# A change to a kernel

A Trainium2 kernel in raw Bass. Each change is traced through the code before it is run; then its result is given, and at the end why.

## The inputs

From the reference program:

~~~python
kernel_name = 'mk_dlrm_tower_d1_rec_r8_f6beb6'
~~~

The reference program's inputs, by name, type and shape:

~~~text
dense_ctx: float32 [2048, 16]
ids: int32 [2048, 40]
tbl_0: float32 [1250, 32]
tbl_1: float32 [1250, 32]
tbl_2: float32 [1000, 32]
tbl_3: float32 [1000, 32]
tbl_4: float32 [125000, 32]
tbl_5: float32 [125000, 32]
tbl_6: float32 [1250, 32]
tbl_7: float32 [12500, 32]
tbl_8: float32 [12500, 32]
tbl_9: float32 [125000, 32]
tbl_10: float32 [1000, 32]
tbl_11: float32 [1000, 32]
tbl_12: float32 [125000, 32]
tbl_13: float32 [1250, 32]
tbl_14: float32 [1000, 32]
tbl_15: float32 [1250, 32]
tbl_16: float32 [12500, 32]
tbl_17: float32 [1000, 32]
tbl_18: float32 [1250, 32]
tbl_19: float32 [1000, 32]
tbl_20: float32 [12500, 32]
tbl_21: float32 [1000, 32]
tbl_22: float32 [12500, 32]
tbl_23: float32 [1250, 32]
tbl_24: float32 [1000, 32]
tbl_25: float32 [12500, 32]
tbl_26: float32 [12500, 32]
tbl_27: float32 [1000, 32]
tbl_28: float32 [125000, 32]
tbl_29: float32 [12500, 32]
tbl_30: float32 [1000, 32]
tbl_31: float32 [1000, 32]
tbl_32: float32 [12500, 32]
tbl_33: float32 [12500, 32]
tbl_34: float32 [1000, 32]
tbl_35: float32 [1000, 32]
tbl_36: float32 [1250, 32]
tbl_37: float32 [125000, 32]
tbl_38: float32 [12500, 32]
tbl_39: float32 [12500, 32]
W_top1: float32 [32, 512]
b_top1: float32 [512]
W_top2: float32 [512, 256]
b_top2: float32 [256]
W_top3: float32 [256, 1]
L0_rec_W: float32 [780, 32, 32]
L0_rec_dense_w: float32 [780, 16]
L0_rec_dense_b: float32 [16]
L0_rec_gamma: float32 [16]
L0_rec_beta: float32 [16]
~~~

## The kernel

This version passes the check below. Lines that stand in the diff are not repeated here, as marked.

~~~python
import concourse.bass as bass
from concourse import mybir
from contextlib import ExitStack
F32 = mybir.dt.float32
F32R = mybir.dt.float32r
I32 = mybir.dt.int32
ALU = mybir.AluOpType
ACT = mybir.ActivationFunctionType
P = 128
# ... lines 10 to 86 stand in the diff
    H1, H2 = w2.shape
    M1, M2 = H1 // P, H2 // P
    C = w1.shape[0]
    assert BLOCKS >= 4 and BLOCKS % 2 == 0 and M1 == 4 and M2 == 2
    with ExitStack() as ctx:
        def sb(name, shape, dt=F32):
            return ctx.enter_context(nc.sbuf_tensor(name, shape, dt))
# ... lines 94 to 119 stand in the diff
        a2 = a1[:, 0:M2, :]
        y_sb = sb("y_sb", [1, BS])
# ... lines 122 to 133 stand in the diff
        dense_in = sem("dense_in")
        params_in = sem("params_in")
        ids_in = [sem(f"ids_in{s}") for s in range(2)]
        context_in = [sem(f"context_in{s}") for s in range(2)]
        gathered = [sem(f"gathered{g}") for g in range(GROUPS)]
        high_weights = sem("high_weights")
        low_weights = sem("low_weights")
        constants = sem("constants")
# ... lines 142 to 162 stand in the diff
                self.k, self.half, self.parity, self.first, self.last = k, half, parity, first, last
            def before(self):
                return Step(self.k - 1, self.half - (1 - self.parity), 1 - self.parity)
            def after(self):
                return Step(self.k + 1, self.half + self.parity, 1 - self.parity)
        def each_block(engine, emit):
            emit(Step(0, 0, 0, first=True))
            with engine.Fori(0, BLOCKS // 2 - 1) as i:
                emit(Step(2 * i + 1, i, 1))
                emit(Step(2 * i + 2, i + 1, 0))
            emit(Step(BLOCKS - 1, BLOCKS // 2 - 1, 1, last=True))
        ACT_STEPS = 9
        NORM_STEPS = 3
        @block.sync
        def _(sp):
            for piece in range(PIECES):
                s = piece % STAGES
                if piece >= STAGES:
                    sp.wait_ge(high_weights, piece - STAGES + 1)
                    sp.wait_ge(low_weights, piece - STAGES + 1)
                for copy in range(2):
                    sp.dma_start(staging[s][copy * E:(copy + 1) * E, :],
                                 w_units[:, piece * PIECE:(piece + 1) * PIECE]).then_inc(weights_in[s], 16)
        @block.gpsimd
        def _(pool):
            pool.memset(identity[:], 0.0).then_inc(constants, 1)
# ... lines 189 to 237 stand in the diff
                act.dma_start(ids_sb[:, b.parity, :, :],
                              ids[bass.ds(b.k * BS, BS), :].rearrange("(t p) f -> p t f", p=P)
                              ).then_inc(ids_in[b.parity], 16)
            def load_context(b):
                act.dma_start(z_cat[D:C, b.parity, :], ctx_t[:, bass.ds(b.k * BS, BS)]
# ... lines 243 to 255 stand in the diff
            act.dma_start(b1_sb[:, :], b1).then_inc(params_in, 16)
            act.dma_start(b2_sb[:, :], b2).then_inc(params_in, 16)
            def split_high(b, g):
                act.wait_ge(gathered[g], BT * GROUP * 16 * (b.k + 1))
                if not b.first or g >= XS_RING:
# ... lines 261 to 274 stand in the diff
                        last = act.activation(slot[half * 64:(half + 1) * 64, :, odd, :],
# ... lines 276 to 293 stand in the diff
                    act.activation(sq_sb[:, :], mlp_ps[0:D, 0, :], ACT.Square).then_inc(mlp_act, 1)
                    act.activation(hc_sb[:, :], mlp_ps[0:D, 0, :], ACT.Copy).then_inc(mlp_act, 1)
                elif stage == "variance":
                    act.activation(std_sb[:, :], mlp_ps[0:D, 0, :], ACT.Sqrt, bias=eps_sb[:, :]
                                   ).then_inc(mlp_act, 1)
                elif stage in ("up_low", "up_high"):
                    for m in range(2):
                        c = 2 * (stage == "up_high") + m
                        act.activation(a1[:, c, :], mlp_ps[:, m, :], ACT.Relu, bias=b1_sb[:, c:c + 1]
                                       ).then_inc(mlp_act, 1)
                elif stage == "middle_3":
                    for m in range(2):
                        last = act.activation(a2[:, m, :], mlp_ps[:, m, :], ACT.Relu,
                                              bias=b2_sb[:, m:m + 1])
                    last.then_inc(mlp_act, 1)
                elif stage == "out":
                    act.activation(y_sb[:, :], mlp_ps[0:1, 0, :], ACT.Copy).then_inc(mlp_act, 1)
                    act.wait_ge(mlp_act, done + ACT_STEPS)
                    act.dma_start(out[bass.ds(b.k * BS, BS), :].rearrange("b o -> o b"), y_sb[:, :]
# ... lines 313 to 360 stand in the diff
                dve.wait_ge(high_weights, piece + 1)
# ... lines 362 to 404 stand in the diff
                dve.wait_ge(normed, NORM_STEPS * b.k + 1)
                dve.tensor_tensor(rstd_sb[:, :], hc_sb[:, :], rstd_sb[:, :], ALU.mult).then_inc(normed, 1)
                dve.wait_ge(normed, NORM_STEPS * b.k + 2)
                dve.tensor_scalar(z_cat[0:D, b.parity, :], rstd_sb[:, :], gamma_sb[:, :], beta_sb[:, :],
# ... lines 409 to 428 stand in the diff
                if not b.first or g >= 1:
                    pe.wait_ge(movers_ready, seq)
                for pair in range(2):
                    for t in range(BT):
                        last = pe.matmul(
                            mover_ps[:, pair, t * P:(t + 1) * P],
                            x_split[:, g % XS_RING, t, 2 * pair:2 * pair + 2, :, :].rearrange("p f h e -> p (f h e)"),
                            identity_r[:, :], start=True, stop=True)
# ... lines 437 to 485 stand in the diff
                if stage == "center":
                    pe.wait_ge(h_copied, b.k + 1)
                elif stage == "variance":
                    pe.wait_ge(mlp_act, done + 2)
            def mlp(b, stage):
                done = ACT_STEPS * b.k
                if stage == "center":
                    last = pe.matmul(mlp_ps[0:D, 0, :], centering[:, :], h_sb[:, :], start=True, stop=True)
                elif stage == "variance":
                    last = pe.matmul(mlp_ps[0:D, 0, :], averaging[:, :], sq_sb[:, :], start=True, stop=True)
                elif stage in ("up_low", "up_high"):
                    if stage == "up_low":
                        pe.wait_ge(mlp_act, done + 3)
                        pe.wait_ge(normed, NORM_STEPS * (b.k + 1))
                        pe.wait_ge(context_in[b.parity], 16 * (b.half + 1))
                    else:
                        pe.wait_ge(mlp_act, done + 5)
                    for m in range(2):
                        c = 2 * (stage == "up_high") + m
                        last = pe.matmul(mlp_ps[:, m, :], w1_sb[:, c * P:(c + 1) * P], z_cat[:, b.parity, :],
                                         start=True, stop=True)
                elif stage != "out":
                    quarter = int(stage[-1])
                    if quarter == 0:
                        pe.wait_ge(mlp_act, done + 7)
                    m = quarter // 2
                    for c in range(quarter % 2 * 2, quarter % 2 * 2 + 2):
                        last = pe.matmul(mlp_ps[:, m, :], w2_sb[:, c, m * P:(m + 1) * P], a1[:, c, :],
                                         start=(c == 0), stop=(c == M1 - 1))
                else:
                    pe.wait_ge(mlp_act, done + 8)
                    for c in range(M2):
# ... lines 518 to 552 stand in the diff
    import numpy as np
    pair = {}
    for i in range(FIELDS):
# ... lines 556 to 577 stand in the diff
def kernel(**inputs):
# ... lines 579 to 590 stand in the diff
    arrays = {name: np.ascontiguousarray(a) for name, a in arrays.items()}
    nc = bacc.Bacc("TRN2", target_bir_lowering=False, num_devices=1)
    aps = {name: nc.dram_tensor(f"in_{name}", a.shape, mybir.dt.from_np(a.dtype), kind="ExternalInput").ap()
           for name, a in arrays.items()}
    out = nc.dram_tensor("out", (arrays["ids"].shape[0], 1), F32, kind="ExternalOutput").ap()
    tables = [aps.pop(f"tbl_{f}") for f in range(FIELDS)]
    interaction_tower(nc, tables=tables, out=out, **aps)
    result = run_bass_kernel_spmd(nc, [{f"in_{name}": a for name, a in arrays.items()}], core_ids=[0])
    return result.results[0]["out"]
~~~

## The check

Each version is built for the chip and then run in the instruction-level simulator with its race detector on. The run must end, and the outputs must be finite and agree with the reference within bounds. A version can fail by a data race, a semaphore race, a deadlock, NaN or inf, wrong values, a read of memory that it has not written, or a refusal by the build. The simulator fills memory that was never written with NaN and refuses most reads of bytes that still belong to an earlier tile.

## Change 1, to the kernel above

~~~diff
--- before.py
+++ after.py
@@ -10,77 +10,54 @@
 FIELDS = 40
 E = 32
 GROUP = 4
-OCTET = 8
 GROUPS = FIELDS // GROUP
-OCTETS = FIELDS // OCTET
 D = 16
+QUADS = 4
 LN_EPS = 1e-3
 BS = 256
 BT = BS // P
-def units_of(j):
-    octet, r = divmod(j, OCTET)
-    own = [] if r == 0 else [("S", octet)] if r <= GROUP else [("D", octet)]
-    return [("D", o) for o in range(octet)] + own
-SIZE = {"S": 1, "D": 2}
 def plan():
-    tiles, left = [], []
-    for j in range(FIELDS):
-        work = units_of(j)
-        while len(work) >= 2:
-            tiles.append([(j, *w) for w in work[:2]])
-            work = work[2:]
-        if work and left and left[0][1:] != (*work[0],):
-            tiles.append(left)
-            left = []
-        left += [(j, *w) for w in work]
-        full = 2 if j < GROUP + 1 or left and left[0][1] == "D" else 4
-        if left and (len(left) == full or j in (OCTET - 1, OCTET)):
-            tiles.append(left)
-            left = []
-    return tiles + [left] * bool(left)
+    tiles = []
+    for g in range(GROUPS):
+        left = []
+        for j in range(GROUP * g, GROUP * (g + 1)):
+            n = g + (j > GROUP * g)
+            tiles += [[(j, w, TILE_UNITS)] for w in range(0, n - n % TILE_UNITS, TILE_UNITS)]
+            if n % TILE_UNITS:
+                seg = (j, n - n % TILE_UNITS, n % TILE_UNITS)
+                if left and (left[-1][1:] != seg[1:] or (len(left) + 1) * seg[2] > TILE_UNITS):
+                    tiles.append(left)
+                    left = []
+                left = left + [seg]
+        tiles += [left] * bool(left)
+    return tiles
+TILE_UNITS = 4
 TILES = plan()
 NT = len(TILES)
-TILE_UNITS = 4
 RING = 3
-assert NT % 2 == 1 and NT % RING == 0
-STEP_OF = [max(seg[0] for seg in tile) for tile in TILES]
-assert STEP_OF == sorted(STEP_OF)
-TILES_BEFORE = [sum(t < j for t in STEP_OF) for j in range(FIELDS + 1)]
-GROUP_USED = [1 + max(i for i, tile in enumerate(TILES) if any(seg[0] // GROUP == g for seg in tile))
-              for g in range(GROUPS)]
-DIRECT_FROM, DIRECT_EVERY = 28, 8
-def doubles_in(i):
-    return sum(kind == "D" for _, kind, _ in TILES[i])
-def is_added(i):
-    return doubles_in(i) > 0 and not (i >= DIRECT_FROM and i % DIRECT_EVERY == 0)
-SUMS_BEFORE = [sum(is_added(i) for i in range(n)) for n in range(NT + 1)]
-NSUM = SUMS_BEFORE[NT]
-SEGMENTS = [seg for tile in TILES for seg in tile]
-UNIT_AT, SEGMENT_AT = {}, {}
-for seg in SEGMENTS:
-    UNIT_AT[seg] = sum(SIZE[other[1]] for other in SEGMENT_AT)
-    SEGMENT_AT[seg] = len(SEGMENT_AT)
-UNITS = sum(SIZE[seg[1]] for seg in SEGMENTS)
-SINGLE_AT = {seg: n for n, seg in enumerate(seg for seg in SEGMENTS if seg[1] == "S")}
-DOUBLE_AT = {seg: n for n, seg in enumerate(seg for seg in SEGMENTS if seg[1] == "D")}
-SINGLES, DOUBLES = len(SINGLE_AT), len(DOUBLE_AT)
-WINDOW_UNITS = 3 * OCTETS
-def window_at(kind, octet):
-    return 3 * octet + (kind == "D")
+assert NT % 2 == 0 and NT % RING == 0
+TILES_BEFORE = [sum(tile[0][0] < GROUP * g for tile in TILES) for g in range(GROUPS + 1)]
+GROUP_OF = [tile[0][0] // GROUP for tile in TILES]
+UNITS_IN = [sum(seg[2] for seg in tile) for tile in TILES]
+UNITS_BEFORE = [sum(UNITS_IN[:i]) for i in range(NT + 1)]
+UNITS = UNITS_BEFORE[NT]
 PIECES = 21
 PIECE = UNITS // PIECES * P
 assert UNITS % PIECES == 0
-FRONT_AT = [38, 0, 5] + [GROUP * g - 3 for g in range(3, GROUPS)]
-SPLIT_FIRST = {3: 8, 4: 12, 5: 16, 6: 20, 7: 24, 8: 28, 9: 31}
-SPLIT_FIRST_NEXT = {0: 35, 1: 37, 2: 38, 3: 39}
-SPLIT = {4: 3, 5: 10, 6: 16, 7: 21, 8: 25, 9: 29}
-SPLIT_NEXT = {0: 30, 1: 33, 2: 35, 3: 37}
-MLP_AT = {24: "center", 25: "variance", 27: "up_low", 28: "up_high", 29: "middle_0", 30: "middle_1",
-          31: "middle_2", 32: "middle_3", 34: "out"}
-MLP_NORM_AT = 26
-MLP_STAGES = len(MLP_AT)
+CONTRACT_LAG = 3
+def inside(g, share):
+    return TILES_BEFORE[g] + int(share * (TILES_BEFORE[g + 1] - TILES_BEFORE[g] - 1))
+SPLIT_AFTER = {inside(g, 0.3): (g + 1) % GROUPS for g in range(GROUPS)}
+FRONT_AFTER = {inside(g, 0.6): (g + 1) % GROUPS for g in range(GROUPS)}
+FIRST_SPLIT_PIECE = 6
+COPY_H_AFTER = CONTRACT_LAG - 1
+MLP_AFTER = {20: "center", 23: "variance", 28: "up_low", 30: "up_high", 33: "middle_0", 34: "middle_1",
+             36: "middle_2", 37: "middle_3", 41: "out"}
+MLP_NORM_AFTER = 25
+STORED_AFTER = 55
+MLP_STAGES = len(MLP_AFTER)
 XS_RING = 5
-def interaction_tower(nc, ids, tables, w_units, dw_doubles, dw_singles, dense_b, gamma, beta, ctx_t,
+def interaction_tower(nc, ids, tables, w_units, dw, dense_b, gamma, beta, ctx_t,
                       w1, b1, w2, b2, w3, out):
     B = ids.shape[0]
     BLOCKS = B // BS
@@ -94,26 +71,25 @@
         def sem(name):
             return ctx.enter_context(nc.semaphore(name))
         w_split = sb("w_split", [P, UNITS * P], F32R)
-        dwd = sb("dwd", [P, DOUBLES, D])
-        dws = sb("dws", [P, SINGLES, D])
-        windows = sb("windows", [P, 2, WINDOW_UNITS, BS])
+        dw_sb = sb("dw_sb", [P, UNITS, D])
+        windows = sb("windows", [P, 2, GROUPS, BS])
         movers = sb("movers", [P, 2, GROUP, BS], F32R)
-        x_nat = sb("x_nat", [P, OCTETS, BT, OCTET * E])
+        x_nat = sb("x_nat", [P, GROUPS, BT, GROUP * E])
         x_split = sb("x_split", [P, XS_RING, BT, GROUP, 2, E], F32R)
         products = sb("products", [P, RING, TILE_UNITS, BS])
-        sums = sb("sums", [P, RING, 2, BS])
         ids_sb = sb("ids_sb", [P, 2, BT, FIELDS], I32)
         identity = sb("identity", [P, P])
         identity_r = sb("identity_r", [P, P], F32R)
-        centering = sb("centering", [D, D])
+        centering = sb("centering", [P, D])
         averaging = sb("averaging", [D, D])
-        db_sb, gamma_sb, beta_sb = sb("db_sb", [D, 1]), sb("gamma_sb", [D, 1]), sb("beta_sb", [D, 1])
+        db_sb, gamma_sb, beta_sb = sb("db_sb", [P, 1]), sb("gamma_sb", [D, 1]), sb("beta_sb", [D, 1])
         w1_sb = sb("w1_sb", [C, H1])
         w2_sb = sb("w2_sb", [P, M1, H2])
         w3_sb = sb("w3_sb", [P, M2])
         b1_sb, b2_sb = sb("b1_sb", [P, M1]), sb("b2_sb", [P, M2])
-        h_sb, hc_sb, sq_sb = sb("h_sb", [D, BS]), sb("hc_sb", [D, BS]), sb("sq_sb", [D, BS])
-        std_sb, rstd_sb = h_sb, sq_sb
+        h_sb = sb("h_sb", [P, BS])
+        hc_sb, sq_sb, std_sb = sb("hc_sb", [D, BS]), sb("sq_sb", [D, BS]), sb("std_sb", [D, BS])
+        rstd_sb = sq_sb
         eps_sb = sb("eps_sb", [D, 1])
         z_cat = sb("z_cat", [C, 2, BS])
         a1 = sb("a1", [P, M1, BS])
@@ -122,12 +98,12 @@
         flats = [windows[0:64, 1, :, :].rearrange("p u b -> p (u b)"),
                  products[0:64, :, :, :].rearrange("p r u b -> p (r u b)")]
         staging = [flat[:, s * PIECE:(s + 1) * PIECE]
-                   for flat, size in zip(flats, (WINDOW_UNITS * BS, RING * TILE_UNITS * BS))
+                   for flat, size in zip(flats, (GROUPS * BS, RING * TILE_UNITS * BS))
                    for s in range(size // PIECE)]
         STAGES = len(staging)
         t_ps = ctx.enter_context(nc.psum_tensor("t_ps", [P, 2, TILE_UNITS, BS], F32))
         mover_ps = ctx.enter_context(nc.psum_tensor("mover_ps", [P, 2, BS], F32))
-        window_ps = ctx.enter_context(nc.psum_tensor("window_ps", [P, 2, BS], F32))
+        window_ps = ctx.enter_context(nc.psum_tensor("window_ps", [P, 2 * BS], F32))
         h_ps = ctx.enter_context(nc.psum_tensor("h_ps", [P, 2 * BS], F32))
         mlp_ps = ctx.enter_context(nc.psum_tensor("mlp_ps", [P, 2, BS], F32))
         weights_in = [sem(f"weights_in{s}") for s in range(len(staging))]
@@ -142,21 +118,19 @@
         identity_rounded = sem("identity_rounded")
         high_split = sem("high_split")
         low_split = sem("low_split")
+        h_cleared = sem("h_cleared")
         movers_transposed = sem("movers_transposed")
         windows_transposed = sem("windows_transposed")
         movers_ready = sem("movers_ready")
         windows_ready = sem("windows_ready")
         t_ready = sem("t_ready")
         multiplied = sem("multiplied")
-        added = sem("added")
         contracted = sem("contracted")
         h_copied = sem("h_copied")
         mlp_mm = sem("mlp_mm")
         mlp_act = sem("mlp_act")
         normed = sem("normed")
         out_done = sem("out_done")
-        def rows_of(g):
-            return x_nat[:, g // 2, :, g % 2 * GROUP * E:(g % 2 + 1) * GROUP * E]
         block = ctx.enter_context(nc.Block())
         class Step:
             def __init__(self, k, half, parity, first=False, last=False):
@@ -189,49 +163,39 @@
             pool.memset(centering[:], -1.0 / D).then_inc(constants, 1)
             pool.memset(averaging[:], 1.0 / D).then_inc(constants, 1)
             pool.memset(eps_sb[:], LN_EPS).then_inc(constants, 1)
-            pool.wait_ge(constants, 4)
-            pool.affine_select(out=identity[:], in_=identity[:], compare_op=ALU.not_equal, fill=1.0, base=0,
-                               pattern=[[-1, P]], channel_multiplier=1).then_inc(constants, 1)
-            pool.affine_select(out=centering[:], in_=centering[:], compare_op=ALU.not_equal,
-                               fill=1.0 - 1.0 / D, base=0, pattern=[[-1, D]], channel_multiplier=1
-                               ).then_inc(constants, 1)
-            def wait_for_slot(b, g):
+            to_be_read = [pool.alloc_register(f"to_be_read{s}") for s in range(2)]
+            pool.reg_mov(to_be_read[0], 1)
+            def finish_constants():
+                pool.wait_ge(constants, 4)
+                pool.affine_select(out=identity[:], in_=identity[:], compare_op=ALU.not_equal, fill=1.0,
+                                   base=0, pattern=[[-1, P]], channel_multiplier=1).then_inc(constants, 1)
+                for q in range(QUADS):
+                    pool.affine_select(out=centering[:], in_=centering[:], compare_op=ALU.not_equal,
+                                       fill=1.0 - 1.0 / D, base=-32 * q, pattern=[[-1, D]],
+                                       channel_multiplier=1).then_inc(constants, 1)
+                    pool.wait_ge(constants, 6 + q)
+            def gather(b, g):
                 if g == 0:
                     pool.wait_ge(ids_in[b.parity], 16 * (b.half + 1))
                 if not b.first:
-                    pool.wait_ge(high_split, GROUPS * (b.k - 1) + g + 1)
-                    pool.wait_ge(low_split, GROUPS * (b.k - 1) + g + 1)
-                    pool.wait_ge(windows_transposed, GROUPS * (b.k - 1) + (g | 1) + 1)
-            def gather(b, g):
+                    count = GROUPS * (b.k - 1) + g + 1 if b.last else to_be_read[g % 2]
+                    pool.wait_ge(low_split, count)
+                    pool.wait_ge(windows_transposed, count)
+                    if not b.last:
+                        pool.reg_add(to_be_read[(g + 1) % 2], to_be_read[g % 2], 1)
                 for t in range(BT):
                     for f in range(GROUP):
                         field = GROUP * g + f
                         pool.indirect_dma_start(
-                            rows_of(g)[:, t, f * E:(f + 1) * E], None, tables[field][:, :],
+                            x_nat[:, g, t, f * E:(f + 1) * E], None, tables[field][:, :],
                             bass.IndirectOffsetOnAxis(ap=ids_sb[:, b.parity, t, field:field + 1], axis=0)
                         ).then_inc(gathered[g], 16)
-            def split_low(b, g):
-                seq = GROUPS * b.k + g
-                pool.wait_ge(gathered[g], BT * GROUP * 16 * (b.k + 1))
-                pool.wait_ge(high_split, seq + 1)
-                xs = x_split[:, g % XS_RING, :, :, :, :]
-                pool.tensor_tensor(xs[:, :, :, 1, :],
-                                   rows_of(g).rearrange("p t (f e) -> p t f e", e=E),
-                                   xs[:, :, :, 0, :].bitcast(F32),
-                                   ALU.subtract).then_inc(low_split, 1)
-            LAG = 2
             def emit(b):
                 for g in range(GROUPS):
-                    wait_for_slot(b, g)
-                    if g >= LAG:
-                        split_low(b, g - LAG)
-                    elif not b.first:
-                        split_low(b.before(), g - LAG + GROUPS)
                     gather(b, g)
+                    if b.first and g == 0:
+                        finish_constants()
             each_block(pool, emit)
-            final = Step(BLOCKS - 1, BLOCKS // 2 - 1, 1)
-            for g in range(GROUPS - LAG, GROUPS):
-                split_low(final, g)
         @block.scalar
         def _(act):
             def load_ids(b):
@@ -243,13 +207,12 @@
                               ).then_inc(context_in[b.parity], 16)
             load_ids(Step(0, 0, 0))
             for dst, src in ((db_sb, dense_b), (gamma_sb, gamma), (beta_sb, beta)):
-                act.dma_start(dst[:, :], src.rearrange("(d o) -> d o", o=1)).then_inc(params_in, 16)
-            for s in range(OCTET):
-                act.dma_start(dwd[s * D:(s + 1) * D, :, :],
-                              dw_doubles[s:s + 1, :, :].broadcast_to([D, DOUBLES, D])).then_inc(dense_in, 16)
+                if dst is db_sb:
+                    act.wait_ge(h_cleared, 2)
+                act.dma_start(dst[0:D, :], src.rearrange("(d o) -> d o", o=1)).then_inc(params_in, 16)
             for s in range(GROUP):
-                act.dma_start(dws[s * E:(s + 1) * E, :, :],
-                              dw_singles[s:s + 1, :, :].broadcast_to([E, SINGLES, D])).then_inc(dense_in, 16)
+                act.dma_start(dw_sb[s * E:(s + 1) * E, :, :], dw[s:s + 1, :, :].broadcast_to([E, UNITS, D])
+                              ).then_inc(dense_in, 16)
             act.dma_start(w1_sb[:, :], w1).then_inc(params_in, 16)
             act.dma_start(w2_sb[:, :, :], w2.rearrange("(m p) n -> p m n", p=P)).then_inc(params_in, 16)
             act.dma_start(w3_sb[:, :], w3).then_inc(params_in, 16)
@@ -261,14 +224,14 @@
                     act.wait_ge(movers_transposed, GROUPS * b.k + g - XS_RING + 1)
                 xs = x_split[:, g % XS_RING, :, :, :, :]
                 act.activation(xs[:, :, :, 0, :],
-                               rows_of(g).rearrange("p t (f e) -> p t f e", e=E),
+                               x_nat[:, g, :, :].rearrange("p t (f e) -> p t f e", e=E),
                                ACT.Copy).then_inc(high_split, 1)
             def evacuate(b, g):
                 seq = GROUPS * b.k + g
                 act.wait_ge(movers_transposed, seq + 1)
                 if not b.first or g >= 2:
                     behind = b if g >= 2 else b.before()
-                    act.wait_ge(t_ready, NT * behind.k + GROUP_USED[(g - 2) % GROUPS])
+                    act.wait_ge(t_ready, NT * behind.k + TILES_BEFORE[(g - 2) % GROUPS + 1])
                 slot = movers[:, g % 2, :, :].rearrange("p (a c) b -> p a c b", c=2)
                 for odd in range(2):
                     for half in range(2):
@@ -276,18 +239,11 @@
                                               mover_ps[odd * 64:(odd + 1) * 64, :, :], ACT.Copy)
                 last.then_inc(movers_ready, 1)
                 act.wait_ge(windows_transposed, seq + 1)
-                octet = g // 2
                 if g == 0 and not b.first:
                     act.wait_ge(multiplied, NT * (b.k - 1) + 1)
-                if g % 2 == 0:
-                    act.activation(windows[:, b.parity, window_at("S", octet), :], window_ps[:, 0, :], ACT.Copy
-                                   ).then_inc(windows_ready, 1)
-                else:
-                    at = window_at("D", octet)
-                    act.activation(windows[:, b.parity, at:at + 2, :], window_ps[:, :, :],
-                                   ACT.Copy).then_inc(windows_ready, 1)
+                act.activation(windows[:, b.parity, g, :], window_ps[:, 0:BS], ACT.Copy).then_inc(windows_ready, 1)
             def mlp(b, stage):
-                stage_no = list(MLP_AT.values()).index(stage)
+                stage_no = list(MLP_AFTER.values()).index(stage)
                 act.wait_ge(mlp_mm, MLP_STAGES * b.k + stage_no + 1)
                 done = ACT_STEPS * b.k
                 if stage == "center":
@@ -313,48 +269,49 @@
                                   ).then_inc(out_done, 16)
             def copy_h(b):
                 act.wait_ge(contracted, NT * (b.k + 1))
-                act.activation(h_sb[:, :], h_ps[32 * b.parity:32 * b.parity + D, 0:BS], ACT.Identity,
+                act.activation(h_sb[:, :], h_ps[:, 0:BS], ACT.Identity,
                                bias=db_sb[:, :]).then_inc(h_copied, 1)
-            act.wait_ge(constants, 6)
+            act.wait_ge(constants, 9)
             act.activation(identity_r[:, :], identity[:, :], ACT.Copy).then_inc(identity_rounded, 1)
-            split_at_piece = {5: 0, 11: 1, 18: 2}
             for piece in range(PIECES):
                 s = piece % STAGES
                 act.wait_ge(weights_in[s], 32 * (piece // STAGES + 1))
                 act.activation(w_split[0:64, piece * PIECE:(piece + 1) * PIECE], staging[s][:, :], ACT.Copy
                                ).then_inc(high_weights, 1)
-                if piece in split_at_piece:
-                    split_high(Step(0, 0, 0, first=True), split_at_piece[piece])
+                if piece == FIRST_SPLIT_PIECE:
+                    split_high(Step(0, 0, 0, first=True), 0)
             evacuate(Step(0, 0, 0, first=True), 0)
             act.wait_ge(params_in, 8 * 16)
             def emit(b):
                 if not b.last:
                     load_ids(b.after())
                 load_context(b)
-                for j in range(FIELDS):
-                    if j == 6 and not b.first:
+                for i in range(NT):
+                    if i == COPY_H_AFTER and not b.first:
                         copy_h(b.before())
-                    if j == 39 and not b.first:
+                    if i in MLP_AFTER and not b.first:
+                        mlp(b.before(), MLP_AFTER[i])
+                    if i == STORED_AFTER and not b.first:
                         act.wait_ge(out_done, 16 * b.k)
-                    if j in MLP_AT and not b.first:
-                        mlp(b.before(), MLP_AT[j])
-                    for g in range(GROUPS):
-                        if (SPLIT_FIRST if b.first else SPLIT).get(g) == j:
-                            split_high(b, g)
-                        if (SPLIT_FIRST_NEXT if b.first else SPLIT_NEXT).get(g) == j and not b.last:
-                            split_high(b.after(), g)
-                        if FRONT_AT[g] == j and g > 0:
-                            evacuate(b, g)
-                    if j == FRONT_AT[0] and not b.last:
-                        evacuate(b.after(), 0)
+                    for events, do in ((FRONT_AFTER, evacuate), (SPLIT_AFTER, split_high)):
+                        if i in events and (events[i] > 0 or not b.last):
+                            do(b if events[i] > 0 else b.after(), events[i])
             each_block(act, emit)
             final = Step(BLOCKS - 1, BLOCKS // 2 - 1, 1)
             copy_h(final)
-            for stage in MLP_AT.values():
+            for stage in MLP_AFTER.values():
                 mlp(final, stage)
             act.wait_ge(out_done, 16 * BLOCKS)
         @block.vector
         def _(dve):
+            dve.memset(h_ps[:, :], 0.0).then_inc(h_cleared, 1)
+            dve.memset(db_sb[:, :], 0.0).then_inc(h_cleared, 1)
+            def split_low(b, g):
+                dve.wait_ge(high_split, GROUPS * b.k + g + 1)
+                dve.wait_ge(gathered[g], BT * GROUP * 16 * (b.k + 1))
+                xs = x_split[:, g % XS_RING, :, :, :, :]
+                dve.tensor_tensor(xs[:, :, :, 1, :], x_nat[:, g, :, :].rearrange("p t (f e) -> p t f e", e=E),
+                                  xs[:, :, :, 0, :].bitcast(F32), ALU.subtract).then_inc(low_split, 1)
             for piece in range(PIECES):
                 s = piece % STAGES
                 dve.wait_ge(weights_in[s], 32 * (piece // STAGES + 1))
@@ -362,43 +319,23 @@
                 at = slice(piece * PIECE, (piece + 1) * PIECE)
                 dve.tensor_tensor(w_split[64:P, at], staging[s][:, :], w_split[0:64, at].bitcast(F32),
                                   ALU.subtract).then_inc(low_weights, 1)
+                if piece == FIRST_SPLIT_PIECE:
+                    split_low(Step(0, 0, 0, first=True), 0)
             dve.wait_ge(params_in, 8 * 16)
-            def window_of(b, tile):
-                w = windows[:, b.parity, :, :]
-                (_, kind, octet), n = tile[0], len(tile)
-                at, size = window_at(kind, octet), SIZE[kind]
-                if n == 1:
-                    return size, w[:, at:at + size, :], None
-                if tile[1][1:] == tile[0][1:]:
-                    return size * n, w[:, at:at + size, :].rearrange("p u b -> p (u b)").unsqueeze(1
-                                     ).broadcast_to([P, n, size * BS]), n
-                if tile[1][1] == "S":
-                    return 3, w[:, at:at + 3, :], None
-                two = w[:, at - 1:at + 5, :].rearrange("p (d u) b -> p d (u b)", d=2)
-                return 4, two[:, :, BS:3 * BS], 2
             def multiply(b, i):
-                tile = TILES[i]
                 n = NT * b.k + i
                 dve.wait_ge(t_ready, n + 1)
-                if TILES_BEFORE[STEP_OF[i]] == i:
-                    dve.wait_ge(windows_ready, GROUPS * b.k + STEP_OF[i] // GROUP + 1)
+                if TILES_BEFORE[GROUP_OF[i]] == i:
+                    dve.wait_ge(windows_ready, GROUPS * b.k + GROUP_OF[i] + 1)
                 if not b.first or i >= RING:
                     dve.wait_ge(contracted, n + 1 - RING)
-                size, window, parts = window_of(b, tile)
-                dst = products[:, i % RING, 0:size, :]
-                t = t_ps[:, (i + b.parity) % 2, 0:size, :]
-                if parts:
-                    dst = dst.rearrange("p (n u) b -> p n (u b)", n=parts)
-                    t = t.rearrange("p (n u) b -> p n (u b)", n=parts)
+                segments = len(TILES[i])
+                _, w, count = TILES[i][0]
+                window = windows[:, b.parity, w:w + count, :].rearrange("p u b -> p (u b)")
+                dst = products[:, i % RING, 0:UNITS_IN[i], :].rearrange("p (s u) b -> p s (u b)", s=segments)
+                t = t_ps[:, i % 2, 0:UNITS_IN[i], :].rearrange("p (s u) b -> p s (u b)", s=segments)
+                window = window.unsqueeze(1).broadcast_to([P, segments, count * BS])
                 dve.tensor_tensor(dst, t, window, ALU.mult).then_inc(multiplied, 1)
-            def add(b, i):
-                if not is_added(i):
-                    return
-                dve.wait_ge(multiplied, NT * b.k + i + 1)
-                nd = doubles_in(i)
-                pair = products[:, i % RING, 0:2 * nd, :].rearrange("p (d h) b -> p d h b", h=2)
-                dve.tensor_tensor(sums[:, i % RING, 0:nd, :], pair[:, :, 0, :], pair[:, :, 1, :], ALU.add
-                                  ).then_inc(added, 1)
             def norm(b):
                 dve.wait_ge(mlp_act, ACT_STEPS * b.k + 3)
                 dve.reciprocal(rstd_sb[:, :], std_sb[:, :]).then_inc(normed, 1)
@@ -409,20 +346,15 @@
                                   ALU.mult, ALU.add).then_inc(normed, 1)
             def emit(b):
                 for i in range(NT):
-                    if i == TILES_BEFORE[MLP_NORM_AT] and not b.first:
+                    multiply(b, i)
+                    if i == MLP_NORM_AFTER and not b.first:
                         norm(b.before())
-                    multiply(b, i)
-                    if i >= 1:
-                        add(b, i - 1)
-                    elif not b.first:
-                        add(b.before(), NT - 1)
+                    if i in SPLIT_AFTER and (SPLIT_AFTER[i] > 0 or not b.last):
+                        split_low(b if SPLIT_AFTER[i] > 0 else b.after(), SPLIT_AFTER[i])
             each_block(dve, emit)
-            final = Step(BLOCKS - 1, BLOCKS // 2 - 1, 1)
-            add(final, NT - 1)
-            norm(final)
+            norm(Step(BLOCKS - 1, BLOCKS // 2 - 1, 1))
         @block.tensor
         def _(pe):
-            CONTRACT_LAG = 3
             def transpose_group(b, g):
                 seq = GROUPS * b.k + g
                 pe.wait_ge(low_split, seq + 1)
@@ -437,49 +369,33 @@
                 last.then_inc(movers_transposed, 1)
                 if not b.first or g >= 1:
                     pe.wait_ge(windows_ready, seq)
-                if g % 2 == 0:
-                    pe.wait_ge(gathered[g], BT * GROUP * 16 * (b.k + 1))
-                    for t in range(BT):
-                        last = pe.transpose(window_ps[:, 0, t * P:(t + 1) * P], rows_of(g)[:, t, :], identity[:, :])
-                else:
-                    pe.wait_ge(gathered[g], BT * GROUP * 16 * (b.k + 1))
-                    for half in range(2):
-                        for t in range(BT):
-                            last = pe.transpose(window_ps[:, half, t * P:(t + 1) * P],
-                                                x_nat[:, g // 2, t, half::2], identity[:, :])
+                pe.wait_ge(gathered[g], BT * GROUP * 16 * (b.k + 1))
+                for t in range(BT):
+                    last = pe.transpose(window_ps[:, t * P:(t + 1) * P], x_nat[:, g, t, :], identity[:, :])
                 last.then_inc(windows_transposed, 1)
             def interact(b, i):
                 n = NT * b.k + i
-                if TILES_BEFORE[STEP_OF[i]] == i:
-                    pe.wait_ge(movers_ready, GROUPS * b.k + STEP_OF[i] // GROUP + 1)
+                if TILES_BEFORE[GROUP_OF[i]] == i:
+                    pe.wait_ge(movers_ready, GROUPS * b.k + GROUP_OF[i] + 1)
                 if not isinstance(n, int) or n >= 2:
                     pe.wait_ge(multiplied, n - 1)
                 at = 0
-                for seg in TILES[i]:
-                    j = seg[0]
-                    for u in range(UNIT_AT[seg], UNIT_AT[seg] + SIZE[seg[1]]):
-                        last = pe.matmul(t_ps[:, (i + b.parity) % 2, at, :], w_split[:, u * P:(u + 1) * P],
+                for j, _, count in TILES[i]:
+                    for _ in range(count):
+                        u = UNITS_BEFORE[i] + at
+                        last = pe.matmul(t_ps[:, i % 2, at, :], w_split[:, u * P:(u + 1) * P],
                                          movers[:, j // GROUP % 2, j % GROUP, :], start=True, stop=True)
                         at += 1
                 last.then_inc(t_ready, 1)
             def contract(b, i):
-                if is_added(i):
-                    pe.wait_ge(added, NSUM * b.k + SUMS_BEFORE[i + 1])
-                else:
-                    pe.wait_ge(multiplied, NT * b.k + i + 1)
-                acc = h_ps[32 * b.parity:32 * b.parity + D, 0:BS]
-                parts, at = [], 0
-                for q, seg in enumerate(TILES[i]):
-                    if seg[1] == "S":
-                        parts.append((dws[:, SINGLE_AT[seg], :], products[:, i % RING, at, :]))
-                    elif is_added(i):
-                        parts.append((dwd[:, DOUBLE_AT[seg], :], sums[:, i % RING, q, :]))
-                    else:
-                        parts += [(dwd[:, DOUBLE_AT[seg], :], products[:, i % RING, at + h, :]) for h in range(2)]
-                    at += SIZE[seg[1]]
-                for q, (dw, moving) in enumerate(parts):
-                    last = pe.matmul(acc, dw, moving, start=(i == 0 and q == 0),
-                                     stop=(i == NT - 1 and q == len(parts) - 1))
+                pe.wait_ge(multiplied, NT * b.k + i + 1)
+                if i == 0 and not b.first:
+                    pe.wait_ge(h_copied, b.k)
+                for at in range(UNITS_IN[i]):
+                    u = UNITS_BEFORE[i] + at
+                    q = u % QUADS
+                    last = pe.matmul(h_ps[32 * q:32 * q + D, 0:BS], dw_sb[:, u, :], products[:, i % RING, at, :],
+                                     start=(u < QUADS), stop=(u >= UNITS - QUADS))
                 last.then_inc(contracted, 1)
             def mlp_waits(b, stage):
                 done = ACT_STEPS * b.k
@@ -518,35 +434,33 @@
                         last = pe.matmul(mlp_ps[0:1, 0, :], w3_sb[:, c:c + 1], a2[:, c, :],
                                          start=(c == 0), stop=(c == M2 - 1))
                 last.then_inc(mlp_mm, 1)
-            pe.wait_ge(constants, 6)
+            pe.wait_ge(constants, 9)
             pe.wait_ge(identity_rounded, 1)
             transpose_group(Step(0, 0, 0, first=True), 0)
             pe.wait_ge(low_weights, PIECES)
             pe.wait_ge(high_weights, PIECES)
-            pe.wait_ge(dense_in, 16 * (OCTET + GROUP))
+            pe.wait_ge(dense_in, 16 * GROUP)
+            pe.wait_ge(h_cleared, 1)
             pe.wait_ge(params_in, 8 * 16)
             def emit(b):
-                for j in range(FIELDS):
-                    if j in MLP_AT and not b.first:
-                        mlp_waits(b.before(), MLP_AT[j])
-                    for g in range(1, GROUPS):
-                        if FRONT_AT[g] == j:
-                            transpose_group(b, g)
-                    if j == FRONT_AT[0] and not b.last:
-                        transpose_group(b.after(), 0)
-                    for i in range(TILES_BEFORE[j], TILES_BEFORE[j + 1]):
-                        interact(b, i)
-                        if i == TILES_BEFORE[j] and j in MLP_AT and not b.first:
-                            mlp(b.before(), MLP_AT[j])
-                        if i >= CONTRACT_LAG:
-                            contract(b, i - CONTRACT_LAG)
-                        elif not b.first:
-                            contract(b.before(), NT + i - CONTRACT_LAG)
+                for i in range(NT):
+                    stage = None if b.first else MLP_AFTER.get(i)
+                    if stage:
+                        mlp_waits(b.before(), stage)
+                    interact(b, i)
+                    if stage:
+                        mlp(b.before(), stage)
+                    if i >= CONTRACT_LAG:
+                        contract(b, i - CONTRACT_LAG)
+                    elif not b.first:
+                        contract(b.before(), NT + i - CONTRACT_LAG)
+                    if i in FRONT_AFTER and (FRONT_AFTER[i] > 0 or not b.last):
+                        transpose_group(b if FRONT_AFTER[i] > 0 else b.after(), FRONT_AFTER[i])
             each_block(pe, emit)
             final = Step(BLOCKS - 1, BLOCKS // 2 - 1, 1)
             for i in range(NT - CONTRACT_LAG, NT):
                 contract(final, i)
-            for stage in MLP_AT.values():
+            for stage in MLP_AFTER.values():
                 mlp_waits(final, stage)
                 mlp(final, stage)
 def layouts(w, dense_w):
@@ -556,22 +470,15 @@
         for j in range(i + 1, FIELDS):
             pair[i, j] = len(pair)
     w_units = np.zeros((E, UNITS, P), w.dtype)
-    dw_doubles = np.zeros((OCTET, DOUBLES, D), dense_w.dtype)
-    dw_singles = np.zeros((GROUP, SINGLES, D), dense_w.dtype)
-    for seg in SEGMENTS:
-        j, kind, octet = seg
-        rows = E // SIZE[kind]
-        for s in range(P // rows):
-            i = OCTET * octet + s
-            if i >= j:
-                continue
-            for h in range(SIZE[kind]):
-                w_units[:, UNIT_AT[seg] + h, s * rows:(s + 1) * rows] = w[pair[i, j]][h::SIZE[kind], :].T
-            if kind == "D":
-                dw_doubles[s, DOUBLE_AT[seg]] = dense_w[pair[i, j]]
-            else:
-                dw_singles[s, SINGLE_AT[seg]] = dense_w[pair[i, j]]
-    return w_units.reshape(E, UNITS * P), dw_doubles, dw_singles
+    dw = np.zeros((GROUP, UNITS, D), dense_w.dtype)
+    order = [(j, first + n) for tile in TILES for j, first, count in tile for n in range(count)]
+    for u, (j, window) in enumerate(order):
+        for s in range(GROUP):
+            i = GROUP * window + s
+            if i < j:
+                w_units[:, u, s * E:(s + 1) * E] = w[pair[i, j]].T
+                dw[s, u] = dense_w[pair[i, j]]
+    return w_units.reshape(E, UNITS * P), dw
 def by_partition(v):
     import numpy as np
     return np.asarray(v).reshape(-1, P).T
@@ -579,12 +486,12 @@
     import numpy as np
     import concourse.bacc as bacc
     from concourse.bass_utils import run_bass_kernel_spmd
-    w_units, dw_doubles, dw_singles = layouts(np.asarray(inputs["L0_rec_W"]), np.asarray(inputs["L0_rec_dense_w"]))
+    w_units, dw = layouts(np.asarray(inputs["L0_rec_W"]), np.asarray(inputs["L0_rec_dense_w"]))
     arrays = {"ids": inputs["ids"]}
     for f in range(FIELDS):
         arrays[f"tbl_{f}"] = inputs[f"tbl_{f}"]
     arrays.update(
-        w_units=w_units, dw_doubles=dw_doubles, dw_singles=dw_singles,
+        w_units=w_units, dw=dw,
         dense_b=inputs["L0_rec_dense_b"], gamma=inputs["L0_rec_gamma"], beta=inputs["L0_rec_beta"],
         ctx_t=np.asarray(inputs["dense_ctx"]).T, w1=inputs["W_top1"], b1=by_partition(inputs["b_top1"]),
         w2=inputs["W_top2"], b2=by_partition(inputs["b_top2"]), w3=by_partition(inputs["W_top3"]))
~~~

### Trace

1. Hunks in order.
 - Plan: `TILES`, `TILES_BEFORE`, `UNITS`, and `SPLIT_AFTER`, `FRONT_AFTER`, `MLP_AFTER` replace the step tables.
 - Allocations: `dw_sb`, 10-slot `windows`, group-wise `x_nat`, `centering`, `db_sb` and `h_sb` on 128 partitions, separate `std_sb`; `sums` goes. `window_ps` is flat.
 - Semaphores: `h_cleared` added, `added` removed.
 - Pool: four selects on `centering`, register-held wait counts, `split_low` removed.
 - Activation: params wait on `h_cleared`, one weights loop, one window copy per group, new event order in `emit`.
 - Vector: memsets of `h_ps` and `db_sb`, `split_low` moved here, simpler `multiply`, `add` removed.
 - Tensor: `transpose_group`, `interact`, `contract` over four quadrants of `h_ps`, new `emit`.
 - Host: `layouts` yields `w_units` and `dw`.

2. The plan by hand. Group 0: j=0 has n=0; j=1,2,3 have n=1 and share one tile of 3 units. Group 1: [4], [5,6], [7]. Group 2: four tiles. Groups 3 to 9: 4, 5, 7, 8, 8, 9, 11. So NT = 60, even and divisible by 3, and `TILES_BEFORE` = 0, 1, 4, 8, 12, 17, 24, 32, 40, 49, 60. Units per group are 4g+3, total 210, and 210 / 21 = 10, so `PIECE` = 1280. Both asserts hold.

3. Staging. The windows flat has 2560 columns, two pieces; products has 3072, two pieces; `STAGES` = 4. Piece 4 waits for both weight counts at 1. Vector writes `products` only after `t_ready`, which follows Tensor's waits for both counts at 21. Activation writes window parity 1 after `multiplied` reaches 1, which is later still. Reuse is ordered.

4. Does memory fit? Main SBUF items in bytes per partition: 107520 + 13440 + 20480 + 8192 + 10240 + 10240 + 12288 = 182400. The rest is about 19 KiB: 1024 for identities, 640 for ids, 6144 for w1 and w2, 4096 for the four h-type buffers, 2048, 4096 and 1024 for `z_cat`, `a1` and `y_sb`, plus small ones. That is near 201600 against about 208 KiB usable (the Trainium skill, SBUF page), about 11 KiB clear. PSUM is 4 + 1 + 1 + 1 + 1 = 8 banks.

5. Quadrants of `h_ps`. Starts fall on u = 0..3, one per quadrant; stops fall on 206..209, which map to quadrants 2, 3, 0, 1. The Trainium skill, PSUM page, puts a start's clearing at bank × quadrant, so u=3 starting in tile 1 leaves quadrants 0 to 2 intact. Rows 16 to 31 of each quadrant are never written by these matmuls and hold the memset's 0. `db_sb` is nonzero only in rows 0 to 15, so the bias enters the sum once. Centering has 1 − 1/D at row 32q + d. The arithmetic holds. The single accumulator is reused after `pe.wait_ge(h_copied, b.k)` in `contract` at i = 0, and the memset is covered by `h_cleared` ≥ 1.

6. Constants: four memsets, one identity select, four centering selects make 9. `constants` is 6 after q = 0 and 9 after q = 3, matching the waits `6 + q` and both waits for 9. `db_sb` is loaded after `act.wait_ge(h_cleared, 2)`.

7. Rings. `t_ps` slot n % 2 is rewritten after `multiplied` ≥ n − 1; `products` slot n % 3 after `contracted` ≥ n − 2. With lag 3, multiply 3 needs contract 0, which Tensor issues right after interact 3. That chain advances.

8. Gather registers: block 1 begins at register 0 = 1, alternates to 10 at g = 9, and hands 11 to register 0 for block 2. The last block uses explicit counts. Consistent with slot reuse of `x_nat`; `low_split` ≥ count also implies the high split was made.

9. The event tables. `inside(g, share)` adds int(share × (tiles in group − 1)). FRONT keys: 0→1, 2→2, 5→3, 9→4, 14→5, 20→6, 28→7, 36→8, 44→9, 55→0. SPLIT keys: 0→1, 1→2, 4→3, 8→4, 13→5, 18→6, 26→7, 34→8, 42→9, 52→0. Since group 0 has one tile, both tables name group 1 at i = 0. Every other group has its split key strictly below its front key. Question: who goes first at i = 0?

10. Activation runs `for events, do in ((FRONT_AFTER, evacuate), (SPLIT_AFTER, split_high)):`. At i = 0 of the first block it issues `evacuate(b, 1)` before `split_high(b, 1)`. The evacuate opens with `act.wait_ge(movers_transposed, seq + 1)`, seq = 1, so it needs 2.

11. Who makes `movers_transposed` 2? Before `each_block`, Tensor transposed only group 0, value 1. At i = 0 Tensor runs interact 0 and then `transpose_group(b, 1)`, which begins `pe.wait_ge(low_split, seq + 1)`, needing 2.

12. Who makes `low_split` 2? Vector's preamble did group 0 at piece 6, value 1. At i = 0 it multiplies tile 0 and calls `split_low(b, 1)`, which waits `dve.wait_ge(high_split, GROUPS * b.k + g + 1)`, again 2.

13. Who makes `high_split` 2? Only `split_high` increments it. The preamble called it once, under `if piece == FIRST_SPLIT_PIECE`, with group 0. The second call is the one queued behind the evacuate of step 10. Could another preamble call exist? The old `split_at_piece` covered groups 0, 1 and 2, but it was removed, and the loop is printed whole. The circle is Activation → Tensor → Vector → Activation, and Pool's gathers cannot break it.

14. Can anything fail before that point? Up to there the run holds the weight split, group 0's transposes and evacuation, interact 0 and multiply 0. For the latter, `movers_ready` 1 and `windows_ready` 1 come from the preamble evacuate of group 0, and `t_ready` 1 from interact 0. All of it is ordered by waits. Lines left out of `split_high` stand behind the blocked wait and cannot matter.

15. Weighing. The stop at i = 0 of block 0 depends on no timing: three in-order queues each wait for the next. No earlier race, bad value or space overrun was found. The forecast is a hang, with `movers_transposed`, `low_split` and `high_split` all left at 1.

Verdict before the run: it deadlocks (chance of passing: 2 in 100).

### Result

The version deadlocked.

~~~text
DeadlockException: Deadlock detected!
simulate(): machine quiescent with 12 timeline(s) still parked — deadlock:
  Core 0: ACT waits for PE, PE waits for DVE, DVE waits for ACT.
  The program has branches, so an instruction said to be still to come may never run.
  Core 0: ACT is stuck at I-1287 (Activation, kernel.py:238): movers_transposed (Sem127) is 1 and must be >= 2. PE I-3351 (Matmult, kernel.py:365) would add 1, but comes 4 instructions after I-3347, where PE is stuck; 38 more instructions would add to it.
  Core 0: PE is stuck at I-3347 (EventSemaphore, just before kernel.py:365): low_split (Sem125) is 1 and must be >= 2. DVE I-2089 (TensorTensor, kernel.py:313) would add 1, but comes 1 instruction after I-2088, where DVE is stuck; 38 more instructions would add to it.
~~~

## Trying a fix

Steps 9 to 13 found it: at i = 0 the tuple puts `evacuate` before `split_high`. `movers_transposed`, `low_split` and, by step 13, `high_split` stay at 1 where 2 is needed. The repair issues the split first, so Activation supplies the count that Vector awaits.

~~~diff
--- before.py
+++ after.py
@@ -294,5 +294,5 @@
                     if i == STORED_AFTER and not b.first:
                         act.wait_ge(out_done, 16 * b.k)
-                    for events, do in ((FRONT_AFTER, evacuate), (SPLIT_AFTER, split_high)):
+                    for events, do in ((SPLIT_AFTER, split_high), (FRONT_AFTER, evacuate)):
                         if i in events and (events[i] > 0 or not b.last):
                             do(b if events[i] > 0 else b.after(), events[i])
~~~

At i = 0 `split_high` for group 1 now precedes the evacuation, so `high_split`, `low_split` and `movers_transposed` can reach 2 in turn. The two tables share only that key, so no other event moves. `split_high` for group 1 waits only on gathers in block 0, and later on transposes already issued. No count or space changes. The remaining risk is a fault in later blocks or left-out lines that the early hang hid. Chance of passing: 88 in 100.

The patched version passed the check.

The run confirms that the swap removes the deadlock and that no fault behind it shows in the check; the patched version was not run on a chip. The risk named above of left-out lines was not there, since the listing and the first diff together print the kernel whole. The patch cures the fault: the Activation split that Vector needs no longer stands behind the evacuation. It gives up no part of the change. A guarded second `split_high` call in the preamble could serve block 0, but the swap also orders the same call in later blocks.

## Why change 1 failed

An increment queued behind a wait in the same engine stream cannot satisfy that wait, directly or through other engines. The rule comes from the code and the run. The Trainium skill, page "TensorE: Matmul & The Clock Gate", calls the ScalarE and VectorE queues strict FIFO and keeps TensorE's matmuls in program order, with only weight loads pulled ahead. By that a chip should hang too; this is inferred, not run.

Before the change, `split_at_piece` covered groups 0 to 2 in the preamble, and groups 0 to 3 of each later block were split during the block before it, by `SPLIT_FIRST_NEXT` for block 1 and by `SPLIT_NEXT` after that.

The trace in hindsight. The forecast was right. Step 9 set up the deciding coincidence, and steps 10 to 13 followed it around the three engines. The message prints no value for `high_split`; the code gives 1. The recount gives the same 60 tiles, 210 units, 182400 bytes and both key tables. The patched version's pass settles the doubts of steps 3 to 8 on staging, space, quadrants, constants, rings and gather registers as far as the check reaches. Step 14 is false where it speaks of lines left out of `split_high`: the listing and the diff together print its whole body. It is also false that they all stand behind the blocked wait, because the preamble call for group 0 runs before it. The forecast did not rest on either point.

To carry over. When event tables computed from tile counts replace hand-set steps, find the indices where two events coincide, and check on each engine that the producing call is issued before the call that waits on its result. Check also which preamble calls once covered the first groups.
